# Reordered start-up of a fused adaLN block kernel: weight transposes interleaved with the first feature tiles, new PSUM bank assignment, reordered loads, merged norm-row moves

A Trainium2 kernel in raw Bass, reviewed for correctness before it was run.

## The reference

~~~python
import numpy as np
import jax
import jax.numpy as jnp
def _softmax(x, axis=-1):
    return jax.nn.softmax(x, axis=axis)
def _gelu(x):
    return jax.nn.gelu(x, approximate=True)
def _silu(x):
    return jax.nn.silu(x)
def _sigmoid(x):
    return jax.nn.sigmoid(x)
def _layernorm(x, axis=-1, eps=1e-05):
    m = jnp.mean(x, axis=axis, keepdims=True)
    v = jnp.var(x, axis=axis, keepdims=True)
    return (x - m) / jnp.sqrt(v + eps)
def _scatter_add(tgt, idx, src, axis=0):
    return tgt.at[idx].add(src)
def _segment_sum(src, seg, n):
    return jax.ops.segment_sum(src, seg, n)
kernel_name = 'mk_adaln_d1_jaxref_r4_d05638'
def setup_inputs(seed: int=0):
    np.random.seed(seed)
    _w = jnp.asarray
    def _L0_attn_setup():
        import jax, jax.numpy as jnp
        import numpy as np
        import math
        N_HEAD = 16
        EPS = 1e-06
        def _phi(x, omega):
            m = omega.shape[1]
            proj = jnp.einsum('bhtd,dm->bhtm', x, omega)
            norm_sq_half = 0.5 * jnp.sum(x * x, axis=-1, keepdims=True)
            return jnp.exp(proj - norm_sq_half) / math.sqrt(m)
        key = jax.random.key(seed)
        ks = jax.random.split(key, 4)
        B, T, C = (2, 256, 256)
        d_h, m = (C // N_HEAD, 128)
        x = jax.random.normal(ks[0], (B, T, C), dtype=jnp.float32)
        W_attn = jax.random.normal(ks[1], (C, 3 * C), dtype=jnp.float32) * (1.0 / math.sqrt(C))
        b_attn = jnp.zeros((3 * C,), dtype=jnp.float32)
        W_proj = jax.random.normal(ks[2], (C, C), dtype=jnp.float32) * (1.0 / math.sqrt(C))
        b_proj = jnp.zeros((C,), dtype=jnp.float32)
        omega = jax.random.normal(ks[3], (d_h, m), dtype=jnp.float32)
        return {'x': x, 'W_attn': W_attn, 'b_attn': b_attn, 'W_proj': W_proj, 'b_proj': b_proj, 'omega': omega}
    _L0_attn_in = _L0_attn_setup()
    def _L0_ffn_setup():
        import jax, jax.numpy as jnp
        import numpy as np
        TOP_K = 2
        key = jax.random.key(seed)
        ks = jax.random.split(key, 7)
        B_, S, D, F, E, R = (2, 512, 256, 1024, 4, 4)
        x = jax.random.normal(ks[0], (B_, S, D), dtype=jnp.float32)
        Wg = jax.random.normal(ks[1], (E, D), dtype=jnp.float32) * (1.0 / np.sqrt(D))
        bg = jnp.zeros((E,), dtype=jnp.float32)
        Wi = jax.random.normal(ks[2], (F, D), dtype=jnp.float32) * (1.0 / np.sqrt(D))
        Wo = jax.random.normal(ks[3], (D, F), dtype=jnp.float32) * (1.0 / np.sqrt(F))
        A = jax.random.normal(ks[4], (E, R, D), dtype=jnp.float32) * (1.0 / np.sqrt(D))
        Bm = jax.random.normal(ks[5], (E, F, R), dtype=jnp.float32) * 0.01
        return {'x': x, 'Wg': Wg, 'bg': bg, 'Wi': Wi, 'Wo': Wo, 'A': A, 'B': Bm}
    _L0_ffn_in = _L0_ffn_setup()
    _L0_c = _w((lambda *s: np.random.randn(*s).astype(np.float32) * 0.05)(2, 256))
    _L0_wmod = _w((lambda *s: np.random.randn(*s).astype(np.float32) * 0.05)(256, 6 * 256) * 256 ** (-0.5))
    _d = {'L0_attn_x': _L0_attn_in['x'], 'L0_attn_W_attn': _L0_attn_in['W_attn'], 'L0_attn_b_attn': _L0_attn_in['b_attn'], 'L0_attn_W_proj': _L0_attn_in['W_proj'], 'L0_attn_b_proj': _L0_attn_in['b_proj'], 'L0_attn_omega': _L0_attn_in['omega'], 'L0_ffn_Wg': _L0_ffn_in['Wg'], 'L0_ffn_bg': _L0_ffn_in['bg'], 'L0_ffn_Wi': _L0_ffn_in['Wi'], 'L0_ffn_Wo': _L0_ffn_in['Wo'], 'L0_ffn_A': _L0_ffn_in['A'], 'L0_ffn_B': _L0_ffn_in['B'], 'L0_c': _L0_c, 'L0_wmod': _L0_wmod}
    _x0 = _d['L0_attn_x']
    _d['L0_attn_x'] = jax.random.normal(jax.random.fold_in(jax.random.key(seed), 1), (2, 2048, 256), dtype=_x0.dtype)
    del _x0
    return _d
def reference(L0_attn_x, L0_attn_W_attn, L0_attn_b_attn, L0_attn_W_proj, L0_attn_b_proj, L0_attn_omega, L0_ffn_Wg, L0_ffn_bg, L0_ffn_Wi, L0_ffn_Wo, L0_ffn_A, L0_ffn_B, L0_c, L0_wmod):
    def _L0_attn_ref(x, W_attn, b_attn, W_proj, b_proj, omega):
        import jax, jax.numpy as jnp
        import numpy as np
        import math
        N_HEAD = 16
        EPS = 1e-06
        def _phi(x, omega):
            m = omega.shape[1]
            proj = jnp.einsum('bhtd,dm->bhtm', x, omega)
            norm_sq_half = 0.5 * jnp.sum(x * x, axis=-1, keepdims=True)
            return jnp.exp(proj - norm_sq_half) / math.sqrt(m)
        B, T, C = x.shape
        nh = N_HEAD
        d_h = C // nh
        qkv = x @ W_attn + b_attn
        q, k, v = jnp.split(qkv, 3, axis=-1)
        q = q.reshape(B, T, nh, d_h).transpose(0, 2, 1, 3)
        k = k.reshape(B, T, nh, d_h).transpose(0, 2, 1, 3)
        v = v.reshape(B, T, nh, d_h).transpose(0, 2, 1, 3)
        scale = 1.0 / math.sqrt(d_h)
        q = q * scale
        k = k * scale
        phi_q = _phi(q, omega)
        phi_k = _phi(k, omega)
        kv = phi_k[..., :, None] * v[..., None, :]
        S = jnp.cumsum(kv, axis=2)
        Z = jnp.cumsum(phi_k, axis=2)
        num = jnp.einsum('bhtm,bhtmd->bhtd', phi_q, S)
        den = jnp.einsum('bhtm,bhtm->bht', phi_q, Z)[..., None] + EPS
        y = num / den
        y = y.transpose(0, 2, 1, 3).reshape(B, T, C)
        return y @ W_proj + b_proj
    def _L0_ffn_ref(x, Wg, bg, Wi, Wo, A, B):
        import jax, jax.numpy as jnp
        import numpy as np
        TOP_K = 2
        E = Wg.shape[0]
        logits = jnp.einsum('bsd,ed->bse', x, Wg) + bg
        scores = jax.nn.softmax(logits, axis=-1)
        topv, topi = jax.lax.top_k(scores, TOP_K)
        w = jnp.sum(jax.nn.one_hot(topi, E, dtype=x.dtype) * topv[..., None], axis=-2)
        base = jnp.einsum('bsd,fd->bsf', x, Wi)
        lora_low = jnp.einsum('bsd,erd->bser', x, A)
        lora = jnp.einsum('bser,efr->bsef', lora_low, B)
        h = jax.nn.relu(base[:, :, None, :] + lora)
        expert_out = jnp.einsum('bsef,df->bsed', h, Wo)
        out = jnp.einsum('bse,bsed->bsd', w, expert_out)
        return out
    x = L0_attn_x
    mod = (_silu(L0_c) @ L0_wmod).reshape(L0_c.shape[0], 6, 1, -1)
    sa, ca, ga, sb, cb, gb = (mod[:, 0], mod[:, 1], mod[:, 2], mod[:, 3], mod[:, 4], mod[:, 5])
    ga = (2 * (ga >= 0) - 1) * jnp.maximum(jnp.abs(ga), 0.25)
    gb = (2 * (gb >= 0) - 1) * jnp.maximum(jnp.abs(gb), 0.25)
    h = _layernorm(x, axis=-1) * (1 + ca) + sa
    x = x + ga * _L0_attn_ref(h, L0_attn_W_attn, L0_attn_b_attn, L0_attn_W_proj, L0_attn_b_proj, L0_attn_omega)
    h = _layernorm(x, axis=-1) * (1 + cb) + sb
    x = x + gb * _L0_ffn_ref(h, L0_ffn_Wg, L0_ffn_bg, L0_ffn_Wi, L0_ffn_Wo, L0_ffn_A, L0_ffn_B)
    return x
_drawn_inputs = setup_inputs
def setup_inputs(seed=0):
    import zlib
    import numpy as np
    out = dict(_drawn_inputs(seed))
    spreads = {'L0_attn_b_attn': (0.0, 0.1), 'L0_attn_b_proj': (0.0, 0.1), 'L0_ffn_bg': (0.0, 0.1)}
    factors = {}
    for name, (base, spread) in spreads.items():
        noise = np.random.default_rng([zlib.crc32(name.encode()), seed]).standard_normal(out[name].shape)
        drawn = base * np.exp(spread * noise) if base else spread * noise
        out[name] = jnp.asarray(drawn.astype(out[name].dtype))
    for name, factor in factors.items():
        out[name] = (out[name] * factor).astype(out[name].dtype)
    return out
~~~

## The kernel before

This version passed the check below.

Parts that the change does not touch are left out, as marked.

~~~python
from contextlib import ExitStack
import concourse.bass as bass
from concourse import mybir
P = 128
B, SEQ, C = 2, 2048, 256
H, DH, M = 16, 16, 128
F, E, R = 1024, 4, 4
T = 512
NT = T // P
KT = C // P
FT = F // P
NB = B * SEQ // T
BLOCKS_PER_ROW = SEQ // T
PAIRS = H // 2
GROUP = 4
GROUPS = H // GROUP
VA = P // GROUP
PAIR_ROWS = 2 * DH
XROWS = 3 * PAIR_ROWS + 4
LORA = E * R
LROWS = 96
LOGIT_ROW = 96
EPS_LN = 1e-5
EPS_DEN = 1e-6 * M
Q_SCALE = DH ** -0.5
TILES = 6
PAD = -3.0e38
AHEAD = {0: 1, 1: 1, 2: 2, 3: 1, 5: 1, 6: 1, 7: 1, 8: 1, 9: 2, 10: 1}
assert sum(AHEAD.values()) == 2 * TILES
HALF = PAIRS // 2
# ... lines 31 to 33 left out
LORA_TILES = FT // 2
ALU = mybir.AluOpType
ACT = mybir.ActivationFunctionType
AX = mybir.AxisListType
F32 = mybir.dt.float32
F32R = mybir.dt.float32r
CONSTS = {"ident": P, "causal": P, "headsum": VA, "prio": E}
# ... lines 41 to 47 left out
def build(nc, x, w_attn, b_attn, w_proj, b_proj, omega, wg, bg, wi, wo, lora_a, lora_b, cond, wmod,
          consts, norm_rows, out, parts_out, norms_out):
    ctx = ExitStack()
    with ctx:
        def sb(name, shape, dt=F32):
            return ctx.enter_context(nc.sbuf_tensor(name, shape, dt))
        def sig(name, per=0):
            return Signal(ctx.enter_context(nc.semaphore(name)), per)
# ... lines 56 to 127 left out
        def bank(name):
            return ctx.enter_context(nc.psum_tensor(name, [P, 512], F32))
        ring = [bank(f"ring{i}") for i in range(4)]
        pa = [bank("pa0"), bank("pa1")]
        prod = ctx.enter_context(nc.psum_tensor("prod", [P, NT, 2, P], F32))
        pb = [prod[:, 2 * b:2 * b + 2].rearrange("p c k m -> p (c k m)") for b in range(2)]
        qk_bank = [pa[0], pa[1], ring[2], ring[3]]
        norm_bank = [pa[0], ring[0]]
        wo_bank, low_bank, lora_bank = [pa[0], pa[1], ring[0], ring[1]], ring[2], [ring[3], pa[0]]
        lead_bank = [pb[0], pb[1], pa[1], ring[0]]
        z_bank = [ring[3], ring[1], ring[0], ring[2]]
        score_bank = lambda q, a: (pa if q else pb)[a]
        proj_bank = lambda tile: pb[tile % 2] if tile < 2 * TILES else ring[tile % 4]
        ld_cond, ld_x, ld_const = sig("ld_cond"), sig("ld_x"), sig("ld_const")
        ld_mod = [sig("ld_mod0"), sig("ld_mod1")]
        ld_wa, ld_bias, ld_om, ld_wi, ld_wo = (sig("ld_" + x) for x in ("wa", "bias", "om", "wi", "wo"))
        ld_lora, ld_wp, ld_low = sig("ld_lora"), sig("ld_wp"), sig("ld_low")
        om_zero, om_high, om_done = sig("om_zero"), sig("om_high"), sig("om_done")
        set_const, set_silu, set_mod = (sig("set_" + x) for x in ("const", "silu", "mod"))
        wa_high, wa_low = sig("wa_high"), sig("wa_low")
        gates_sb, set_gate = sig("gates_sb"), sig("set_gate")
        set_act, mods_ps, gates_ps, set_pool = sig("set_act"), sig("mods_ps"), sig("gates_ps"), sig("set_pool")
        wp_done = sig("wp_done")
        bias_gated = sig("bias_gated")
        late_pe, late_vec, late_act = sig("late_pe"), sig("late_vec"), sig("late_act")
        x_loaded, tok_free = sig("x_loaded", 16), sig("tok_free", 1)
        ln1_vec, ln1_pool, hn_ready = sig("ln1_vec", 10), sig("ln1_pool", 2), sig("hn_ready", 4)
        hT_ps, hT_r, hT_parts = sig("hT_ps", 2), sig("hT_r", 4), sig("hT_parts", 2)
        qk_ps, sq_ready = sig("qk_ps", 4), sig("sq_ready", 4)
        qk_split = sig("qk_split", 4)
        norm_mm, norm_full, norm_split = sig("norm_mm", 2), sig("norm_full", 2), sig("norm_split", 2)
        qk_out = [sig(name, 4 * 16) for name in ("qk0_out", "qk1_out")]
        norm_out = [sig(name, 2 * 16) for name in ("norm0_out", "norm1_out")]
        moved = [sig(name, 7 * 16) for name in ("moved0", "moved1")]
        v_ps, v_done = sig("v_ps", 2), sig("v_done", 2)
        proj_ps, exp_done = sig("proj_ps", PAIRS * TILES), sig("exp_done", PAIRS * TILES)
        a_ps, am_done = sig("a_ps", H), sig("am_done", H)
        prod_ps, d_ps = sig("prod_ps", 2 * GROUPS), sig("d_ps", GROUPS)
        copied = [sig("copied0", GROUPS), sig("copied1", GROUPS)]
        s_step, read_ps = sig("s_step", (NT + 1) * GROUPS), sig("read_ps", GROUPS)
# ... lines 168 to 185 left out
        out_rows = out.rearrange("b (n t p) c -> (b n) p t c", p=P, t=NT)
        def block_rows(rows, n):
            return rows[n] if isinstance(n, int) else rows[bass.ds(n, 1)].rearrange("o p t c -> p (o t) c")
        def over_tiles(row, k):
            return row.rearrange("p (o w) -> p o w", o=1).broadcast_to([P, k, row.shape[1]])
        def lora_cols(tile, half):
# ... lines 192 to 196 left out
        def _(sp):
            def load(signal, *pairs):
                for dst, src in pairs:
                    sp.dma_start(dst, src, allow_slow_non_contiguous=True).then_inc(signal.sem, 16)
            row_bc = lambda ap, w: ap.rearrange("(o c) -> o c", o=1).broadcast_to([P, w])
            load(ld_cond, *((cT[:, k, :], cond[:, k * P:(k + 1) * P].rearrange("b p -> p b")) for k in range(KT)))
            load(ld_x, (tok[:], x_rows[0]))
            load(ld_const, (const[:], consts))
            w_rows = lambda w, k, cols: w[k * P:(k + 1) * P, cols]
            load(ld_mod[0], *((wmod_raw[0][k], w_rows(wmod, k, slice(0, 2 * C))) for k in range(KT)))
            load(ld_wa, *((wa_raw[k], w_rows(w_attn, k, slice(0, 3 * C))) for k in range(KT)))
            load(ld_bias, (qk_bias[:], b_attn[0:2 * C].rearrange("(j p) -> p j", p=P)))
            sp.wait_ge(om_zero.sem, 1)
            load(ld_om, *((om_f[k * PAIR_ROWS + a * DH:k * PAIR_ROWS + (a + 1) * DH, a * M:(a + 1) * M], omega)
                          for a in range(2) for k in range(3)))
            load(ld_om, (om_f[3 * PAIR_ROWS:XROWS, :], norm_rows))
            load(ld_mod[1], *((wmod_raw[1][k], w_rows(wmod, k, slice(2 * C, 6 * C))) for k in range(KT)))
            load(ld_bias, (v_bias[:], row_bc(b_attn[2 * C:3 * C], C)))
            load(ld_wi, *((wi_raw[k].rearrange("p (t d) -> p t d", t=FT // 2),
                           wi.rearrange("(k t p) d -> k p t d", k=2, p=P)[k]) for k in range(2)))
            load(ld_wo, *((wo_raw[k], w_rows(wo, k, slice(0, F))) for k in range(KT)))
            load(ld_lora, (lora_raw.rearrange("p t e r -> p e t r"), lora_b.rearrange("e (p t) r -> p e t r", p=P)))
            sp.wait_ge(set_pool.sem, 1)
            a_rows = lora_a.rearrange("e r d -> (e r) d")
            load(ld_low, *((low_raw[32 * q:32 * q + LORA, :], a_rows) for q in range(3)),
                 (low_raw[LOGIT_ROW:LOGIT_ROW + E, :], wg))
            load(ld_wp, (bp_row, row_bc(b_proj, C)), (wp, w_proj.rearrange("(k p) n -> p k n", p=P)),
# ... lines 224 to 226 left out
            def front_moves(n):
                def send(j):
                    wait(sp, qk_split, n, j + 1)
                    for part, src in enumerate((qk_r, qk_l)):
                        sp.dma_start(parts_out[part, j], src[:, j, :].bitcast(F32)).then_inc(qk_out[j // 2].sem, 16)
                for half in range(2):
                    send(2 * half)
                    send(2 * half + 1)
                    wait(sp, norm_split, n, half + 1)
                    rows = slice(2 * half * VA, 2 * (half + 1) * VA)
                    for part, src in enumerate((norm_r, norm_l)):
                        sp.dma_start(norms_out[part, rows], src[rows, :].bitcast(F32)).then_inc(norm_out[half].sem, 16)
                    wait(sp, qk_out[half], n, qk_out[half].per)
                    for copy, part in enumerate((0, 0, 1)):
                        src = parts_out[part, 2 * half:2 * half + 2].rearrange("k (i r) t -> r (k i) t", r=PAIR_ROWS)
                        sp.dma_start(xq[copy * PAIR_ROWS:(copy + 1) * PAIR_ROWS, half]
                                     .rearrange("r k i t -> r (k i) t").bitcast(F32), src).then_inc(moved[half].sem, 16)
                    wait(sp, norm_out[half], n, norm_out[half].per)
                    for part in range(2):
                        for a in range(2):
                            row = 3 * PAIR_ROWS + 2 * part + a
                            src = norms_out[part, rows].rearrange("(k r) t -> k r t", r=VA)[:, a * GROUP:(a + 1) * GROUP]
                            sp.dma_start(xq[row:row + 1, half].bitcast(F32),
                                         src.rearrange("(o k) i t -> o k i t", o=1)).then_inc(moved[half].sem, 16)
            def ffn_stores(n):
                dst = block_rows(out_rows, n)
                for b in range(2):
                    wait(sp, fin, n, b + 1)
                    sp.dma_start(dst[:, 2 * b:2 * b + 2, :],
                                 tg[:, b, :].rearrange("p (t c) -> p t c", t=2)).then_inc(out_done.sem, 16)
            front_moves(0)
            sp.wait_ge(wp_done.sem, B)
            sp.sem_inc(tok_free.sem, 1)
            sp.dma_start(xr[:], x_rows[0]).then_inc(xr_loaded.sem, 16)
            with sp.Fori(0, NB - 1) as i:
                wait(sp, tok_free, i, 1)
                sp.dma_start(tok[:], block_rows(x_rows, i + 1)).then_inc(x_loaded.sem, 16)
                front_moves(i + 1)
                ffn_stores(i)
                sp.dma_start(xr[:], block_rows(x_rows, i + 1)).then_inc(xr_loaded.sem, 16)
            ffn_stores(NB - 1)
            wait(sp, out_done, NB, out_done.per)
        @block.tensor
        def _(pe):
# ... lines 271 to 274 left out
            def setup_mods(step):
                pe.wait_ge(ld_mod[step].sem, 16 * KT)
                pe.wait_ge(set_silu.sem, 3)
                for m, which in enumerate((1, 0, 4, 3)):
# ... lines 279 to 283 left out
                            mm = pe.matmul(pa[0][:, col:col + B],
                                      wmod_raw[step][k][:, (which - 2 * step) * C + half * P:][:, 0:P],
                                      sT[:, k, :], start=k == 0, stop=k == KT - 1)
                mm.then_inc(mods_ps.sem, 1)
            def setup_gates():
                pe.wait_ge(set_silu.sem, 4)
                for which, dst in ((2, pb[0]), (5, pb[1])):
                    for b in range(B):
                        for k in range(KT):
                            mm = pe.matmul(dst[:, b * C:(b + 1) * C], s_rep[:, k, b, :],
                                           wmod_raw[1][k][:, (which - 2) * C:(which - 1) * C],
                                           start=k == 0, stop=k == KT - 1)
                    mm.then_inc(gates_ps.sem, 1)
# ... lines 297 to 302 left out
            def qk(n, j, ks=range(KT)):
# ... lines 304 to 309 left out
                if KT - 1 in ks:
                    mm.then_inc(qk_ps.sem, 1)
            def norms(n, half):
                wait(pe, sq_ready, n, 2 * half + 2)
                if half == 0:
                    wait(pe, qk_split, n, 1)
                for j in (2 * half, 2 * half + 1):
                    mm = pe.matmul(norm_bank[half][j * VA:(j + 1) * VA, :], headsum, qk_sq[:, j, :],
# ... lines 318 to 322 left out
                    tt = slice(t * P, (t + 1) * P)
                    for k in range(KT):
                        mm = split3(dst, h_r[:, k, tt], h_l[:, k, tt],
                                    wa_r[:, k, 2 * C:3 * C], wa_l[:, k, 2 * C:3 * C], k == 0, k == KT - 1)
                    if t % 2:
                        mm.then_inc(v_ps.sem, 1)
            def setup_late():
                pe.wait_ge(ld_wi.sem, 16 * 2)
                wait(pe, norm_split, 0, 2)
                wait(pe, qk_split, 0, 4)
                for k in range(KT):
                    for half in range(2):
                        for t in range(4):
                            mm = pe.transpose(ring[2 * k + half][:, t * P:(t + 1) * P],
                                              wi_raw[half][:, t * C + k * P:t * C + (k + 1) * P], ident)
                        mm.then_inc(late_pe.sem, 1)
                pe.wait_ge(ld_wo.sem, 16 * KT)
                pe.wait_ge(set_mod.sem, 4)
                for q in range(4):
                    if q >= 2:
                        pe.wait_ge(late_vec.sem, q - 1)
                    for t in range(2):
                        for k in range(KT):
                            f = (2 * q + t) * P
                            mm = pe.transpose(wo_bank[q][:, (t * KT + k) * P:(t * KT + k + 1) * P],
                                              wo_raw[k][:, f:f + P], ident)
                    mm.then_inc(late_pe.sem, 1)
                pe.wait_ge(ld_low.sem, 16 * 4)
                pe.wait_ge(late_vec.sem, 3)
                for k in range(KT):
                    mm = pe.transpose(low_bank[:, k * P:(k + 1) * P], low_raw[:, k * P:(k + 1) * P], ident)
                mm.then_inc(late_pe.sem, 1)
                pe.wait_ge(set_pool.sem, 9)
                for half, src in enumerate((mk1, mk2)):
                    pe.wait_ge(late_vec.sem, 4 + half)
                    for t in range(LORA_TILES):
                        mm = pe.transpose(lora_bank[half][0:LROWS, t * P:(t + 1) * P], src[:, t, :], ident)
                    mm.then_inc(late_pe.sem, 1)
            def features(n, p, tiles=range(TILES), lead=False):
                for k in tiles:
                    tile = p * TILES + k
                    dst = lead_bank[tile % 4] if lead else proj_bank(tile)
                    if tile == 0:
                        wait(pe, moved[0], n, moved[0].per)
                    if tile == PAIRS // 2 * TILES:
                        wait(pe, moved[1], n, moved[1].per)
                    if lead and tile >= 4:
                        wait(pe, exp_done, n, tile - 3)
                    if not lead and 2 <= tile < 2 * TILES:
                        wait(pe, exp_done, n, tile - 1)
                    if tile >= 2 * TILES + 4:
                        wait(pe, exp_done, n, tile - 3)
                    if k < 4:
                        mm = pe.matmul(dst[:], omega_x[:, k // 2 * M:(k // 2 + 1) * M], xq[:, p // HALF, k % 2, p % HALF, :],
# ... lines 377 to 383 left out
            def scores(n, q, a):
                if q:
                    wait(pe, exp_done, n, q * TILES + 2 * a + 2)
                if q == 0:
                    wait(pe, exp_done, n, 2 * TILES)
                if q == 1:
                    wait(pe, scaled, n, 2 * a + 2)
# ... lines 391 to 397 left out
            def products(n, gr):
                if gr == 0:
                    wait(pe, v_done, n, 2)
                else:
                    wait(pe, y_step, n, 3 * gr)
                wait(pe, am_done, n, GROUP * (gr + 1))
                wait(pe, exp_done, n, 2 * TILES * (gr + 1))
                for c in range(NT):
                    for j in range(GROUP):
# ... lines 407 to 428 left out
                for c in range(NT):
                    mm = pe.transpose(prod[:, c, 0, :], oT_sb[:, c, :], ident)
                mm.then_inc(o_ps.sem, 1)
            def attend(n, front_next):
                scores(n, 0, 0)
                scores(n, 0, 1)
                features(n, 2, range(4))
                scores(n, 1, 0)
                features(n, 2, range(4, TILES))
                scores(n, 1, 1)
                features(n, 3, range(4))
                for gr in range(GROUPS):
                    more = gr + 1 < GROUPS
# ... lines 442 to 470 left out
                    elif more and front_next:
                        wait(pe, exp_done, n, PAIRS * TILES)
                        transpose1(n + 1)
            def y_transpose(n):
# ... lines 475 to 479 left out
            def projection(n, front_next):
                wait(pe, yT_done, n, KT)
                pe.wait_ge(wp_done.sem, B)
                if front_next:
                    wait(pe, qk_split, n + 1, 2)
                    wait(pe, norm_split, n + 1, 1)
                row = n // BLOCKS_PER_ROW
                for t in range(NT):
# ... lines 488 to 502 left out
            def ffn_head(n, front_next):
# ... lines 504 to 523 left out
                if front_next:
                    wait(pe, norm_split, n + 1, 2)
                base(n, 2)
                wait(pe, low_high, n, 1)
# ... lines 528 to 538 left out
            def experts(n, front_next):
# ... lines 540 to 542 left out
                for f in range(FT + 3):
                    if f < FT:
# ... lines 545 to 547 left out
                        pe.matmul(z_bank[f % 4][:], lora_w[:, w], low1, start=False,
                                  stop=True).then_inc(z1_ps.sem, 1)
                    if f == 0:
                        wait(pe, rt, n, 22)
# ... lines 552 to 554 left out
                    if 1 <= f <= FT:
# ... lines 556 to 559 left out
                        pe.matmul(z_bank[(f - 1) % 4][:], lora_w[:, w], low2, start=False, stop=True,
                                  skip_group_check=True).then_inc(z2_ps.sem, 1)
                    if front_next:
                        for _ in range(AHEAD.get(f, 0)):
# ... lines 564 to 578 left out
            pe.wait_ge(wa_low.sem, KT)
            pe.wait_ge(set_mod.sem, 2)
            for k in range(KT):
                for j in range(2):
                    qk(0, j, [k])
            qk(0, 2)
            norms(0, 0)
            qk(0, 3)
            norms(0, 1)
            pe.wait_ge(wa_low.sem, 2 * KT)
            values(0)
            wait(pe, qk_split, 0, 4)
            wait(pe, norm_split, 0, 1)
            setup_mods(1)
            wait(pe, v_done, 0, 2)
            setup_gates()
            setup_late()
            pe.wait_ge(om_done.sem, 1)
            pe.wait_ge(gates_sb.sem, 2)
            pe.wait_ge(late_vec.sem, 8)
            features(0, 0, lead=True)
            features(0, 1, lead=True)
            pe.wait_ge(late_act.sem, 11)
            pe.wait_ge(late_vec.sem, 10)
            def after_attend(n, front_next):
                if front_next:
                    qk(n + 1, 3, [0])
                    norms(n + 1, 0)
                y_transpose(n)
                if front_next:
# ... lines 609 to 622 left out
        def _(act):
            def setup():
                act.wait_ge(ld_cond.sem, 16 * KT)
                act.activation(sT[:], cT[:], ACT.Exp, scale=-1.0).then_inc(set_act.sem, 1)
                act.wait_ge(ld_wa.sem, 16 * KT)
                qk, v = slice(0, 2 * C), slice(2 * C, 3 * C)
                for k in range(KT):
                    act.activation(wa_r[:, k, qk], wa_raw[k][:, qk], ACT.Copy, scale=Q_SCALE).then_inc(wa_high.sem, 1)
                for k in range(KT):
                    act.activation(wa_r[:, k, v], wa_raw[k][:, v], ACT.Copy).then_inc(wa_high.sem, 1)
            def setup_bias():
                act.wait_ge(ld_bias.sem, 16 * 2)
                act.activation(qk_bias[:], qk_bias[:], ACT.Copy, scale=Q_SCALE).then_inc(set_act.sem, 1)
            def setup_gates():
                for q, dst in enumerate((ga_rows, gb_rows)):
                    act.wait_ge(gates_ps.sem, q + 1)
                    act.activation(dst, pb[q].rearrange("p (b c) -> p b c", b=B), ACT.Copy).then_inc(gates_sb.sem, 1)
            def front_hT(n):
                wait(act, mod1_set, n, 1)
                for k in range(KT):
                    wait(act, hT_ps, n, k + 1)
                    for dst in (h_f, h_r):
                        act.activation(dst[:, k, :], ring[k][:], ACT.Identity, bias=mod1_now[:, KT + k:KT + k + 1],
                                       scale=mod1_now[:, k:k + 1]).then_inc(hT_r.sem, 1)
            def front_qk(n, j):
# ... lines 648 to 650 left out
                act.activation(qk_sq[:, j, :], qk_bank[j][:], ACT.Square,
                               bias=qk_bias[:, col:col + 1]).then_inc(sq_ready.sem, 1)
            def front_norm(n, half):
                wait(act, norm_mm, n, half + 1)
                rows = slice(2 * half * VA, 2 * (half + 1) * VA)
                act.activation(norm_r[rows], norm_bank[half][rows], ACT.Copy).then_inc(norm_full.sem, 1)
            def setup_late():
                for q in range(4):
                    act.wait_ge(late_pe.sem, q + 1)
                    w = slice(q % 2 * T, (q % 2 + 1) * T)
                    act.activation(wi_r[:, q // 2, w], ring[q][:], ACT.Copy).then_inc(late_act.sem, 1)
                for q in range(4):
                    act.wait_ge(late_pe.sem, 5 + q)
                    act.activation(wo_r[:, 2 * q:2 * q + 2, :].rearrange("p t c -> p (t c)"), wo_bank[q][:],
                                   ACT.Copy).then_inc(late_act.sem, 1)
                act.wait_ge(late_pe.sem, 9)
                act.activation(low_t[:].rearrange("p k m -> p (k m)"), low_bank[:, 0:KT * P],
                               ACT.Copy).then_inc(late_act.sem, 1)
                for half in range(2):
                    act.wait_ge(late_pe.sem, 10 + half)
                    act.activation(lora_cols(lora_w[:], half), lora_bank[half][0:LROWS, :].rearrange("r (t p) -> r t p", p=P),
                                   ACT.Copy).then_inc(late_act.sem, 1)
            def features(n, q, tiles, lead=False):
                for k in tiles:
                    tile = q * TILES + k
# ... lines 676 to 683 left out
                    else:
                        dst = (phq[:, slot, 2 * (q % 2) + k // 2, :], phkT[:, q % 2, k // 2, :])[k % 2]
                        src = bank_of[:]
                    act.activation(dst, src, ACT.Exp).then_inc(exp_done.sem, 1)
            def attend(n, front_next):
                features(n, 2, range(TILES))
                for gr in range(GROUPS):
# ... lines 691 to 694 left out
                    act.activation(prod_sb[:, 0:2].rearrange("p c k m -> p (c k m)"), pb[0],
                                   ACT.Copy).then_inc(copied[0].sem, 1)
                    if ahead < PAIRS:
                        features(n, ahead, range(4, TILES))
# ... lines 699 to 702 left out
            def y_copy(n):
                for k in range(KT):
                    wait(act, yT_ps, n, k + 1)
                    act.activation(yT[:, k, :], ring[k][:], ACT.Copy).then_inc(yT_done.sem, 1)
            def ffn(n, front_next):
                wait(act, ln2_pool, n, 2)
# ... lines 709 to 715 left out
                for k in range(KT):
                    wait(act, h2_full[k], n, 1)
                    act.activation(h_r[:, k, :], h_f[:, k, :], ACT.Copy).then_inc(h2_r.sem, 1)
                wait(act, lg_ps, n, 1)
                act.activation(lg, ring[2][:], ACT.Copy).then_inc(lg_done.sem, 1)
                act.activation(low.bitcast(F32R), ring[2][0:LROWS, :], ACT.Copy).then_inc(low_high.sem, 1)
                wait(act, rt, n, 10)
                act.activation(exo[:], ex[:], ACT.Exp).then_inc(rt_exp.sem, 1)
                tile = 0
                for f in range(FT + 3):
# ... lines 726 to 730 left out
                    if f == 0:
                        wait(act, rho_ps, n, 1)
                        act.activation(rho, pa[1][:], ACT.Copy).then_inc(rho_done.sem, 1)
                    for _ in range(AHEAD.get(f, 0) if front_next else 0):
                        features(n + 1, tile // TILES, [tile % TILES])
                        tile += 1
                    if 1 <= f <= FT:
# ... lines 738 to 742 left out
                        if k >= 3:
                            wait(act, wo_mm, n, k - 2)
                        act.activation(g_r[:, k % 3, :], g[:, k % 4, :], ACT.Copy).then_inc(g_high.sem, 1)
            setup()
            setup_bias()
            front_hT(0)
            act.wait_ge(set_act.sem, 2)
            for half in range(2):
                front_qk(0, 2 * half)
                front_qk(0, 2 * half + 1)
                front_norm(0, half)
            setup_gates()
            setup_late()
            features(0, 0, range(TILES), lead=True)
            features(0, 1, range(TILES), lead=True)
            def after_attend(n, front_next):
                if front_next:
                    front_qk(n + 1, 0)
                    front_qk(n + 1, 1)
                    front_norm(n + 1, 0)
                y_copy(n)
                if front_next:
# ... lines 765 to 774 left out
        def _(dve):
# ... lines 776 to 805 left out
            def setup_omega():
                low = slice(PAIR_ROWS, 2 * PAIR_ROWS)
                dve.wait_ge(ld_om.sem, 16 * 7)
                dve.tensor_copy(omega_x[:], om_f).then_inc(om_high.sem, 1)
                dve.wait_ge(om_high.sem, 1)
                dve.tensor_tensor(omega_x[low, :], om_f[low, :], omega_x[low, :].bitcast(F32),
                                  ALU.subtract).then_inc(om_done.sem, 1)
            def setup_wa(cols):
                for k in range(KT):
                    dve.wait_ge(wa_high.sem, (k if cols == 0 else KT + k) + 1)
                    w = slice(0, 2 * C) if cols == 0 else slice(2 * C, 3 * C)
                    if cols == 0:
# ... lines 818 to 826 left out
            def aggregate(n, vec):
# ... lines 828 to 831 left out
                dve.tensor_scalar(neg_mean[:], mv[:, :, 0], -1.0, None, ALU.mult).then_inc(vec.sem, 1)
            def normalize_apply(n, src, pool, ready):
                wait(dve, pool, n, 1)
                for t in range(NT if src is tok else 2):
# ... lines 836 to 852 left out
            def split_h(n, rounded, per, parts, ks=range(KT)):
                for k in ks:
                    wait(dve, rounded, n, per * (k + 1))
                    dve.tensor_tensor(h_l[:, k, :], h_f[:, k, :], h_r[:, k, :].bitcast(F32),
                                      ALU.subtract).then_inc(parts.sem, 1)
            def split_qk(n, j):
                wait(dve, sq_ready, n, j + 1)
                col = j % 2 * 2 + j // 2
                dve.scalar_tensor_tensor(qk_l[:, j, :], qk_bank[j][:], qk_bias[:, col:col + 1],
                                         qk_r[:, j, :].bitcast(F32), ALU.add, ALU.subtract).then_inc(qk_split.sem, 1)
            def split_norm(n, half):
                wait(dve, norm_full, n, half + 1)
                rows = slice(2 * half * VA, 2 * (half + 1) * VA)
                dve.tensor_tensor(norm_l[rows], norm_bank[half][rows], norm_r[rows].bitcast(F32),
                                  ALU.subtract).then_inc(norm_split.sem, 1)
            def values(n, halves=range(2)):
                for b in halves:
                    wait(dve, v_ps, n, b + 1)
                    dve.tensor_tensor(v_ones[:, 2 * b:2 * b + 2, :, 0:DH],
                                      pb[b].rearrange("p (t h d) -> p t h d", t=2, d=DH),
                                      over_tiles(v_bias[:], 2).rearrange("p t (h d) -> p t h d", d=DH),
                                      ALU.add).then_inc(v_done.sem, 1)
            def setup_late():
                for q in range(4):
                    dve.wait_ge(late_act.sem, q + 1)
                    w = slice(q % 2 * T, (q % 2 + 1) * T)
                    dve.tensor_tensor(wi_l[:, q // 2, w], ring[q][:], wi_r[:, q // 2, w].bitcast(F32),
                                      ALU.subtract).then_inc(late_vec.sem, 1)
                for q in range(4):
                    dve.wait_ge(late_act.sem, 5 + q)
                    two = slice(2 * q, 2 * q + 2)
                    dve.tensor_tensor(wo_l[:, two, :].rearrange("p t c -> p (t c)"), wo_bank[q][:],
                                      wo_r[:, two, :].rearrange("p t c -> p (t c)").bitcast(F32),
                                      ALU.subtract).then_inc(late_vec.sem, 1)
                for half in range(2):
                    dve.wait_ge(late_act.sem, 10 + half)
                    dve.tensor_tensor(lora_cols(lora_w[32:64], half),
                                      lora_bank[half][32:64, :].rearrange("r (t p) -> r t p", p=P),
                                      lora_cols(lora_w[32:64].bitcast(F32), half), ALU.subtract).then_inc(late_vec.sem, 1)
            def causal_scores(n, q, a):
                wait(dve, a_ps, n, 2 * q + a + 1)
                dve.tensor_tensor(am[:, 2 * (q % 2) + a, :].rearrange("p (c t) -> p c t", c=NT),
# ... lines 895 to 957 left out
            def residual(n):
                wait(dve, xr_biased, n, 1)
                for b in range(2):
                    wait(dve, prj_ps, n, b + 1)
                    two = xr[:, 2 * b:2 * b + 2, :].rearrange("p t c -> p (t c)")
                    dve.tensor_tensor(two, pa[b][:], two, ALU.add).then_inc(x2_step.sem, 1)
                    wait(dve, x2_step, n, b + 1)
                    for t in (2 * b, 2 * b + 1):
# ... lines 966 to 1040 left out
            def finish(n):
                wait(dve, wo_mm, n, FT)
                for t in range(NT):
                    dve.scalar_tensor_tensor(tg[:, t // 2, t % 2 * C:(t % 2 + 1) * C],
# ... lines 1045 to 1064 left out
            normalize_apply(0, tok, ln1_pool, hn_ready)
            setup_mods(0)
            setup_wa(0)
            split_h(0, hT_r, 2, hT_parts)
            setup_wa(1)
            setup_omega()
            for half in range(2):
                split_qk(0, 2 * half)
                split_qk(0, 2 * half + 1)
                split_norm(0, half)
            dve.wait_ge(ld_bias.sem, 16 * 2)
            values(0)
            setup_mods(1)
            setup_late()
            dve.wait_ge(ld_wp.sem, 16 * 3)
            dve.wait_ge(bias_gated.sem, 1)
            def after_attend(n, front_next):
                if front_next:
                    split_norm(n + 1, 0)
# ... lines 1084 to 1103 left out
        def _(pool):
# ... lines 1105 to 1108 left out
            def setup_lora():
                pool.wait_ge(ld_lora.sem, 16)
                pool.wait_ge(set_pool.sem, 3)
                for half, mk in enumerate((mk1, mk2)):
                    for q in range(3):
                        pool.tensor_copy(mk[:, :, 32 * q:32 * q + LORA].rearrange("p t (e r) -> p t e r", r=R),
                                         lora_raw[:, LORA_TILES * half:LORA_TILES * (half + 1)])\
                            .then_inc(set_pool.sem, 1)
            def gate(q, rows):
                pool.wait_ge(gates_sb.sem, q + 1)
                pool.tensor_scalar(half_sign, rows, 0.0, 0.5, ALU.is_ge, ALU.subtract).then_inc(set_gate.sem, 1)
                pool.wait_ge(set_gate.sem, 4 * q + 1)
                pool.tensor_tensor(rows, rows, half_sign, ALU.mult).then_inc(set_gate.sem, 1)
                pool.wait_ge(set_gate.sem, 4 * q + 2)
                pool.tensor_scalar(rows, rows, 0.125, 4.0, ALU.max, ALU.mult).then_inc(set_gate.sem, 1)
                pool.wait_ge(set_gate.sem, 4 * q + 3)
                pool.tensor_tensor(rows, rows, half_sign, ALU.mult).then_inc(set_gate.sem, 1)
                pool.wait_ge(set_gate.sem, 4 * q + 4)
            def gate_bias():
# ... lines 1128 to 1141 left out
            def attend(n, front_next):
                row = n // BLOCKS_PER_ROW
                src = mod2[:, row, 0:2 * C] if isinstance(n, int) else \
                    mod2[:, bass.ds(row, 1), 0:2 * C].rearrange("p o c -> p (o c)")
                pool.tensor_copy(mod2_now[:], src).then_inc(mod2_set.sem, 1)
                if front_next:
                    rstd_of(n + 1, ln1_vec, ln1_pool)
            def residual(n):
                wait(pool, xr_loaded, n, 16)
                wait(pool, mod2_set, n, 1)
                two = xr[:]
                pool.tensor_tensor(two, two, over_tiles(bpg_now, NT), ALU.add).then_inc(xr_biased.sem, 1)
            setup()
            pool.wait_ge(set_const.sem, 1)
# ... lines 1156 to 1186 left out
_INS = ['L0_attn_x', 'L0_attn_W_attn', 'L0_attn_b_attn', 'L0_attn_W_proj', 'L0_attn_b_proj', 'L0_attn_omega',
        'L0_ffn_Wg', 'L0_ffn_bg', 'L0_ffn_Wi', 'L0_ffn_Wo', 'L0_ffn_A', 'L0_ffn_B', 'L0_c', 'L0_wmod',
        'consts', 'norm_rows']
def kernel(**inputs):
# ... lines 1191 to 1196 left out
    for name in _INS:
        a = np.ascontiguousarray(inputs[name])
        arrays[f"in_{name}"] = a
        args.append(nc.dram_tensor(f"in_{name}", a.shape, mybir.dt.from_np(a.dtype), kind="ExternalInput").ap())
    out = nc.dram_tensor("out_x", (B, SEQ, C), F32, kind="ExternalOutput").ap()
    parts_out = nc.dram_tensor("qk_parts", (2, 4, P, T), F32, kind="Internal").ap()
    norms_out = nc.dram_tensor("norm_parts", (2, P, T), F32, kind="Internal").ap()
# ... lines 1204 to 1207 left out
~~~

## The change

The change shortens the start-up before the first attention block. Feature tiles for the first two head pairs start as soon as their operands land, and the transposes of `wi`, `wo`, the low-rank and LoRA weights fill the gaps. Gates, lead features and late transposes get a new PSUM bank assignment, and VectorE now does the whole `wi` rounding split so ScalarE is free for the exponentials. The two bias loads get their own semaphores, the omega loads move behind the big weights, and each pair of norm-row DMAs becomes one two-row DMA.

~~~diff
--- before.py
+++ after.py
@@ -132,16 +132,18 @@
         prod = ctx.enter_context(nc.psum_tensor("prod", [P, NT, 2, P], F32))
         pb = [prod[:, 2 * b:2 * b + 2].rearrange("p c k m -> p (c k m)") for b in range(2)]
         qk_bank = [pa[0], pa[1], ring[2], ring[3]]
         norm_bank = [pa[0], ring[0]]
-        wo_bank, low_bank, lora_bank = [pa[0], pa[1], ring[0], ring[1]], ring[2], [ring[3], pa[0]]
-        lead_bank = [pb[0], pb[1], pa[1], ring[0]]
+        lead_bank = [pb[0], pb[1], ring[2], ring[3]]
+        gate_bank = [pa[1], ring[1]]
+        late_bank = [ring[0], pa[0], ring[1], pa[1]]
+        low_bank, lora_bank = ring[2], [ring[3], ring[0]]
         z_bank = [ring[3], ring[1], ring[0], ring[2]]
         score_bank = lambda q, a: (pa if q else pb)[a]
         proj_bank = lambda tile: pb[tile % 2] if tile < 2 * TILES else ring[tile % 4]
         ld_cond, ld_x, ld_const = sig("ld_cond"), sig("ld_x"), sig("ld_const")
         ld_mod = [sig("ld_mod0"), sig("ld_mod1")]
-        ld_wa, ld_bias, ld_om, ld_wi, ld_wo = (sig("ld_" + x) for x in ("wa", "bias", "om", "wi", "wo"))
+        ld_wa, ld_qkb, ld_vb, ld_om, ld_wi, ld_wo = (sig("ld_" + x) for x in ("wa", "qkb", "vb", "om", "wi", "wo"))
         ld_lora, ld_wp, ld_low = sig("ld_lora"), sig("ld_wp"), sig("ld_low")
         om_zero, om_high, om_done = sig("om_zero"), sig("om_high"), sig("om_done")
         set_const, set_silu, set_mod = (sig("set_" + x) for x in ("const", "silu", "mod"))
         wa_high, wa_low = sig("wa_high"), sig("wa_low")
@@ -149,17 +151,18 @@
         set_act, mods_ps, gates_ps, set_pool = sig("set_act"), sig("mods_ps"), sig("gates_ps"), sig("set_pool")
         wp_done = sig("wp_done")
         bias_gated = sig("bias_gated")
         late_pe, late_vec, late_act = sig("late_pe"), sig("late_vec"), sig("late_act")
+        wi_high = sig("wi_high")
         x_loaded, tok_free = sig("x_loaded", 16), sig("tok_free", 1)
         ln1_vec, ln1_pool, hn_ready = sig("ln1_vec", 10), sig("ln1_pool", 2), sig("hn_ready", 4)
         hT_ps, hT_r, hT_parts = sig("hT_ps", 2), sig("hT_r", 4), sig("hT_parts", 2)
         qk_ps, sq_ready = sig("qk_ps", 4), sig("sq_ready", 4)
         qk_split = sig("qk_split", 4)
         norm_mm, norm_full, norm_split = sig("norm_mm", 2), sig("norm_full", 2), sig("norm_split", 2)
         qk_out = [sig(name, 4 * 16) for name in ("qk0_out", "qk1_out")]
         norm_out = [sig(name, 2 * 16) for name in ("norm0_out", "norm1_out")]
-        moved = [sig(name, 7 * 16) for name in ("moved0", "moved1")]
+        moved = [sig(name, 5 * 16) for name in ("moved0", "moved1")]
         v_ps, v_done = sig("v_ps", 2), sig("v_done", 2)
         proj_ps, exp_done = sig("proj_ps", PAIRS * TILES), sig("exp_done", PAIRS * TILES)
         a_ps, am_done = sig("a_ps", H), sig("am_done", H)
         prod_ps, d_ps = sig("prod_ps", 2 * GROUPS), sig("d_ps", GROUPS)
@@ -204,18 +207,18 @@
             load(ld_const, (const[:], consts))
             w_rows = lambda w, k, cols: w[k * P:(k + 1) * P, cols]
             load(ld_mod[0], *((wmod_raw[0][k], w_rows(wmod, k, slice(0, 2 * C))) for k in range(KT)))
             load(ld_wa, *((wa_raw[k], w_rows(w_attn, k, slice(0, 3 * C))) for k in range(KT)))
-            load(ld_bias, (qk_bias[:], b_attn[0:2 * C].rearrange("(j p) -> p j", p=P)))
+            load(ld_qkb, (qk_bias[:], b_attn[0:2 * C].rearrange("(j p) -> p j", p=P)))
+            load(ld_mod[1], *((wmod_raw[1][k], w_rows(wmod, k, slice(2 * C, 6 * C))) for k in range(KT)))
+            load(ld_vb, (v_bias[:], row_bc(b_attn[2 * C:3 * C], C)))
+            load(ld_wi, *((wi_raw[k].rearrange("p (t d) -> p t d", t=FT // 2),
+                           wi.rearrange("(k t p) d -> k p t d", k=2, p=P)[k]) for k in range(2)))
+            load(ld_wo, *((wo_raw[k], w_rows(wo, k, slice(0, F))) for k in range(KT)))
             sp.wait_ge(om_zero.sem, 1)
             load(ld_om, *((om_f[k * PAIR_ROWS + a * DH:k * PAIR_ROWS + (a + 1) * DH, a * M:(a + 1) * M], omega)
                           for a in range(2) for k in range(3)))
             load(ld_om, (om_f[3 * PAIR_ROWS:XROWS, :], norm_rows))
-            load(ld_mod[1], *((wmod_raw[1][k], w_rows(wmod, k, slice(2 * C, 6 * C))) for k in range(KT)))
-            load(ld_bias, (v_bias[:], row_bc(b_attn[2 * C:3 * C], C)))
-            load(ld_wi, *((wi_raw[k].rearrange("p (t d) -> p t d", t=FT // 2),
-                           wi.rearrange("(k t p) d -> k p t d", k=2, p=P)[k]) for k in range(2)))
-            load(ld_wo, *((wo_raw[k], w_rows(wo, k, slice(0, F))) for k in range(KT)))
             load(ld_lora, (lora_raw.rearrange("p t e r -> p e t r"), lora_b.rearrange("e (p t) r -> p e t r", p=P)))
             sp.wait_ge(set_pool.sem, 1)
             a_rows = lora_a.rearrange("e r d -> (e r) d")
             load(ld_low, *((low_raw[32 * q:32 * q + LORA, :], a_rows) for q in range(3)),
@@ -242,13 +245,12 @@
                         sp.dma_start(xq[copy * PAIR_ROWS:(copy + 1) * PAIR_ROWS, half]
                                      .rearrange("r k i t -> r (k i) t").bitcast(F32), src).then_inc(moved[half].sem, 16)
                     wait(sp, norm_out[half], n, norm_out[half].per)
                     for part in range(2):
-                        for a in range(2):
-                            row = 3 * PAIR_ROWS + 2 * part + a
-                            src = norms_out[part, rows].rearrange("(k r) t -> k r t", r=VA)[:, a * GROUP:(a + 1) * GROUP]
-                            sp.dma_start(xq[row:row + 1, half].bitcast(F32),
-                                         src.rearrange("(o k) i t -> o k i t", o=1)).then_inc(moved[half].sem, 16)
+                        row = 3 * PAIR_ROWS + 2 * part
+                        src = norms_out[part, rows].rearrange("(k r) t -> k r t", r=VA)[:, 0:2 * GROUP]
+                        sp.dma_start(xq[row:row + 2, half].bitcast(F32),
+                                     src.rearrange("k (a i) t -> a k i t", a=2)).then_inc(moved[half].sem, 16)
             def ffn_stores(n):
                 dst = block_rows(out_rows, n)
                 for b in range(2):
                     wait(sp, fin, n, b + 1)
@@ -286,9 +288,9 @@
                                       sT[:, k, :], start=k == 0, stop=k == KT - 1)
                 mm.then_inc(mods_ps.sem, 1)
             def setup_gates():
                 pe.wait_ge(set_silu.sem, 4)
-                for which, dst in ((2, pb[0]), (5, pb[1])):
+                for which, dst in ((2, gate_bank[0]), (5, gate_bank[1])):
                     for b in range(B):
                         for k in range(KT):
                             mm = pe.matmul(dst[:, b * C:(b + 1) * C], s_rep[:, k, b, :],
                                            wmod_raw[1][k][:, (which - 2) * C:(which - 1) * C],
@@ -325,37 +327,40 @@
                         mm = split3(dst, h_r[:, k, tt], h_l[:, k, tt],
                                     wa_r[:, k, 2 * C:3 * C], wa_l[:, k, 2 * C:3 * C], k == 0, k == KT - 1)
                     if t % 2:
                         mm.then_inc(v_ps.sem, 1)
-            def setup_late():
+            def setup_wi(k):
                 pe.wait_ge(ld_wi.sem, 16 * 2)
-                wait(pe, norm_split, 0, 2)
-                wait(pe, qk_split, 0, 4)
-                for k in range(KT):
-                    for half in range(2):
-                        for t in range(4):
-                            mm = pe.transpose(ring[2 * k + half][:, t * P:(t + 1) * P],
-                                              wi_raw[half][:, t * C + k * P:t * C + (k + 1) * P], ident)
-                        mm.then_inc(late_pe.sem, 1)
+                if k == 0:
+                    wait(pe, norm_split, 0, 2)
+                    pe.wait_ge(set_mod.sem, 4)
+                else:
+                    pe.wait_ge(gates_sb.sem, 2)
+                for half in range(2):
+                    for t in range(4):
+                        mm = pe.transpose(late_bank[2 * k + half][:, t * P:(t + 1) * P],
+                                          wi_raw[half][:, t * C + k * P:t * C + (k + 1) * P], ident)
+                    mm.then_inc(late_pe.sem, 1)
+            def setup_wo():
                 pe.wait_ge(ld_wo.sem, 16 * KT)
-                pe.wait_ge(set_mod.sem, 4)
                 for q in range(4):
-                    if q >= 2:
-                        pe.wait_ge(late_vec.sem, q - 1)
+                    pe.wait_ge(late_vec.sem, q + 1)
                     for t in range(2):
                         for k in range(KT):
                             f = (2 * q + t) * P
-                            mm = pe.transpose(wo_bank[q][:, (t * KT + k) * P:(t * KT + k + 1) * P],
+                            mm = pe.transpose(late_bank[q][:, (t * KT + k) * P:(t * KT + k + 1) * P],
                                               wo_raw[k][:, f:f + P], ident)
                     mm.then_inc(late_pe.sem, 1)
+            def setup_low():
                 pe.wait_ge(ld_low.sem, 16 * 4)
-                pe.wait_ge(late_vec.sem, 3)
+                wait(pe, exp_done, 0, 2 * TILES)
                 for k in range(KT):
                     mm = pe.transpose(low_bank[:, k * P:(k + 1) * P], low_raw[:, k * P:(k + 1) * P], ident)
                 mm.then_inc(late_pe.sem, 1)
                 pe.wait_ge(set_pool.sem, 9)
                 for half, src in enumerate((mk1, mk2)):
-                    pe.wait_ge(late_vec.sem, 4 + half)
+                    if half == 1:
+                        pe.wait_ge(late_vec.sem, 5)
                     for t in range(LORA_TILES):
                         mm = pe.transpose(lora_bank[half][0:LROWS, t * P:(t + 1) * P], src[:, t, :], ident)
                     mm.then_inc(late_pe.sem, 1)
             def features(n, p, tiles=range(TILES), lead=False):
@@ -431,8 +436,10 @@
                 mm.then_inc(o_ps.sem, 1)
             def attend(n, front_next):
                 scores(n, 0, 0)
                 scores(n, 0, 1)
+                pe.wait_ge(late_act.sem, 7)
+                pe.wait_ge(late_vec.sem, 10)
                 features(n, 2, range(4))
                 scores(n, 1, 0)
                 features(n, 2, range(4, TILES))
                 scores(n, 1, 1)
@@ -583,24 +590,25 @@
                     qk(0, j, [k])
             qk(0, 2)
             norms(0, 0)
             qk(0, 3)
-            norms(0, 1)
             pe.wait_ge(wa_low.sem, 2 * KT)
             values(0)
+            norms(0, 1)
             wait(pe, qk_split, 0, 4)
             wait(pe, norm_split, 0, 1)
             setup_mods(1)
+            setup_gates()
+            pe.wait_ge(om_done.sem, 1)
             wait(pe, v_done, 0, 2)
-            setup_gates()
-            setup_late()
-            pe.wait_ge(om_done.sem, 1)
-            pe.wait_ge(gates_sb.sem, 2)
-            pe.wait_ge(late_vec.sem, 8)
-            features(0, 0, lead=True)
-            features(0, 1, lead=True)
-            pe.wait_ge(late_act.sem, 11)
-            pe.wait_ge(late_vec.sem, 10)
+            features(0, 0, range(4), lead=True)
+            setup_wi(0)
+            features(0, 0, range(4, TILES), lead=True)
+            features(0, 1, range(2), lead=True)
+            setup_wi(1)
+            features(0, 1, range(2, TILES), lead=True)
+            setup_wo()
+            setup_low()
             def after_attend(n, front_next):
                 if front_next:
                     qk(n + 1, 3, [0])
                     norms(n + 1, 0)
@@ -630,14 +638,14 @@
                     act.activation(wa_r[:, k, qk], wa_raw[k][:, qk], ACT.Copy, scale=Q_SCALE).then_inc(wa_high.sem, 1)
                 for k in range(KT):
                     act.activation(wa_r[:, k, v], wa_raw[k][:, v], ACT.Copy).then_inc(wa_high.sem, 1)
             def setup_bias():
-                act.wait_ge(ld_bias.sem, 16 * 2)
+                act.wait_ge(ld_qkb.sem, 16)
                 act.activation(qk_bias[:], qk_bias[:], ACT.Copy, scale=Q_SCALE).then_inc(set_act.sem, 1)
             def setup_gates():
                 for q, dst in enumerate((ga_rows, gb_rows)):
                     act.wait_ge(gates_ps.sem, q + 1)
-                    act.activation(dst, pb[q].rearrange("p (b c) -> p b c", b=B), ACT.Copy).then_inc(gates_sb.sem, 1)
+                    act.activation(dst, gate_bank[q][:].rearrange("p (b c) -> p b c", b=B), ACT.Copy).then_inc(gates_sb.sem, 1)
             def front_hT(n):
                 wait(act, mod1_set, n, 1)
                 for k in range(KT):
                     wait(act, hT_ps, n, k + 1)
@@ -655,14 +663,10 @@
                 rows = slice(2 * half * VA, 2 * (half + 1) * VA)
                 act.activation(norm_r[rows], norm_bank[half][rows], ACT.Copy).then_inc(norm_full.sem, 1)
             def setup_late():
                 for q in range(4):
-                    act.wait_ge(late_pe.sem, q + 1)
-                    w = slice(q % 2 * T, (q % 2 + 1) * T)
-                    act.activation(wi_r[:, q // 2, w], ring[q][:], ACT.Copy).then_inc(late_act.sem, 1)
-                for q in range(4):
                     act.wait_ge(late_pe.sem, 5 + q)
-                    act.activation(wo_r[:, 2 * q:2 * q + 2, :].rearrange("p t c -> p (t c)"), wo_bank[q][:],
+                    act.activation(wo_r[:, 2 * q:2 * q + 2, :].rearrange("p t c -> p (t c)"), late_bank[q][:],
                                    ACT.Copy).then_inc(late_act.sem, 1)
                 act.wait_ge(late_pe.sem, 9)
                 act.activation(low_t[:].rearrange("p k m -> p (k m)"), low_bank[:, 0:KT * P],
                                ACT.Copy).then_inc(late_act.sem, 1)
@@ -751,11 +755,11 @@
                 front_qk(0, 2 * half)
                 front_qk(0, 2 * half + 1)
                 front_norm(0, half)
             setup_gates()
-            setup_late()
             features(0, 0, range(TILES), lead=True)
             features(0, 1, range(TILES), lead=True)
+            setup_late()
             def after_attend(n, front_next):
                 if front_next:
                     front_qk(n + 1, 0)
                     front_qk(n + 1, 1)
@@ -873,20 +877,22 @@
                                       over_tiles(v_bias[:], 2).rearrange("p t (h d) -> p t h d", d=DH),
                                       ALU.add).then_inc(v_done.sem, 1)
             def setup_late():
                 for q in range(4):
-                    dve.wait_ge(late_act.sem, q + 1)
+                    dve.wait_ge(late_pe.sem, q + 1)
                     w = slice(q % 2 * T, (q % 2 + 1) * T)
-                    dve.tensor_tensor(wi_l[:, q // 2, w], ring[q][:], wi_r[:, q // 2, w].bitcast(F32),
+                    dve.tensor_copy(wi_r[:, q // 2, w], late_bank[q][:]).then_inc(wi_high.sem, 1)
+                    dve.wait_ge(wi_high.sem, q + 1)
+                    dve.tensor_tensor(wi_l[:, q // 2, w], late_bank[q][:], wi_r[:, q // 2, w].bitcast(F32),
                                       ALU.subtract).then_inc(late_vec.sem, 1)
                 for q in range(4):
-                    dve.wait_ge(late_act.sem, 5 + q)
+                    dve.wait_ge(late_act.sem, q + 1)
                     two = slice(2 * q, 2 * q + 2)
-                    dve.tensor_tensor(wo_l[:, two, :].rearrange("p t c -> p (t c)"), wo_bank[q][:],
+                    dve.tensor_tensor(wo_l[:, two, :].rearrange("p t c -> p (t c)"), late_bank[q][:],
                                       wo_r[:, two, :].rearrange("p t c -> p (t c)").bitcast(F32),
                                       ALU.subtract).then_inc(late_vec.sem, 1)
                 for half in range(2):
-                    dve.wait_ge(late_act.sem, 10 + half)
+                    dve.wait_ge(late_act.sem, 6 + half)
                     dve.tensor_tensor(lora_cols(lora_w[32:64], half),
                                       lora_bank[half][32:64, :].rearrange("r (t p) -> r t p", p=P),
                                       lora_cols(lora_w[32:64].bitcast(F32), half), ALU.subtract).then_inc(late_vec.sem, 1)
             def causal_scores(n, q, a):
@@ -1067,14 +1073,16 @@
             setup_wa(0)
             split_h(0, hT_r, 2, hT_parts)
             setup_wa(1)
             setup_omega()
-            for half in range(2):
-                split_qk(0, 2 * half)
-                split_qk(0, 2 * half + 1)
-                split_norm(0, half)
-            dve.wait_ge(ld_bias.sem, 16 * 2)
+            split_qk(0, 0)
+            split_qk(0, 1)
+            split_norm(0, 0)
+            split_qk(0, 2)
+            split_qk(0, 3)
+            dve.wait_ge(ld_vb.sem, 16)
             values(0)
+            split_norm(0, 1)
             setup_mods(1)
             setup_late()
             dve.wait_ge(ld_wp.sem, 16 * 3)
             dve.wait_ge(bias_gated.sem, 1)
~~~

## The check

The check is the build for the chip, then a run in the instruction-level simulator with its race detector on. The run must end, and the outputs must be finite and agree with the reference within bounds. The ways it can end:

A. it passes
B. a data race: two accesses to the same memory (SBUF, PSUM or DRAM) that nothing orders, a PSUM bank conflict among them
C. a semaphore race: a wait that different increments can meet, or an increment or clear that is not ordered with a wait and can change what the wait sees
D. deadlock or hang: instructions wait on each other for ever, whether the build finds the cycle, the simulator stops, or the run times out
E. NaN or inf turns up in an output or on the way
F. wrong values: finite, but they differ from the reference by more than the check allows
G. a read of memory that was never written or still holds another tile's data, or an access out of bounds
H. the build refuses the kernel: no space, an operand or instruction that the hardware rules do not allow, or a check of the builder such as low-precision accumulation
I. the chip stops the program with an error

## The review, before the run

**PSUM banks, in PE order.** The PSUM page of the Trainium skill makes two engines on one bank and quadrant an error, so each reuse needs an ordering wait.
- `setup_mods(1)` writes pa0 after `wait(pe, norm_split, 0, 1)`, so the last reader of `norm_bank[0]` is done.
- Gates write pa1 and ring1. pa1 is covered by `wait(pe, qk_split, 0, 4)`. ring1 last held hT, which ScalarE read before the qk products existed.
- Lead tiles use pb0, pb1, ring2 and ring3. `v_done` 2 covers pb, and `qk_split` 4 covers the rings. From tile 4 on, `exp_done >= tile - 3` is exactly the previous user of a four-bank rotation.
- `setup_wi(0)` uses ring0 after `norm_split` 2 and pa0 after `set_mod` 4.
- `setup_wi(1)` uses ring1 and pa1 after `gates_sb` 2.
- `setup_wo` refills bank q after `late_vec >= q + 1`. That count follows the VectorE subtract, which itself waits on the copy through `wi_high`.
- `setup_low` uses ring2 and ring3 after `exp_done` 12. The second LoRA half uses ring0 after `late_vec` 5, the first `wo` subtract.
- The first attention scores use pb after `exp_done` 12. Tiles 12–15 (ring) and the q=1 scores (pa) come after `late_act` 7 and `late_vec` 10.

**Counts.**
- `late_pe` is 4 wi + 4 wo + 1 low + 2 LoRA = 11. VectorE waits for 1–4, and ScalarE for 5–8, 9, 10 and 11.
- `late_act` is 4 + 1 + 2 = 7. VectorE waits for 1–4, then 6 and 7, correctly skipping 5 (low).
- `late_vec` is 4 + 4 + 2 = 10.
- The two constant waits inside `attend` equal final values, so they pass at once on later trips.
- `moved` gets three copies plus two norm DMAs per half, 5 × 16, matching the new `per`.
- `ld_qkb` and `ld_vb` each count one DMA and are waited at 16. The DMA page of the skill says only the full increment means the data landed, and that is what is waited for.

**Deadlock.**
- VectorE now runs `values(0)` before `split_norm(0, 1)`, and PE issues `values(0)` before `norms(0, 1)`, so the orders agree.
- ScalarE runs gates, twelve exponentials, then late copies. Besides their own loads, PE's `wi` and `wo` transposes need only VectorE, gates already evacuated, or exponentials already fed.
- The last LoRA half needs `late_act` 1, which ScalarE reaches after tile 11. PE has issued that tile by then.
- SP's `om_zero` wait sits later but depends on nothing downstream. No cycle was found.

**Merged norm DMA.** The old source row is `a * GROUP + i`. The new `"k (a i) t -> a k i t"` gives the same row for a=0,1, landing on partitions `row` and `row + 1`. Destination shape is [2, 2, 4, 512]. The LoRA load already uses four-dimensional patterns.

**Numerics and layout.** `late_bank[2 * k + half]` maps to `wi_r[:, q // 2, w]` as before. VectorE rounding into the F32R tile has a precedent in `omega_x`. PE uses `wi_r` only after `late_vec` 10.

**Least trusted place.** The SBUF definitions are not shown. `wi_raw`, `wo_raw`, `low_raw` and `mk1/mk2` look like views, perhaps into buffers used later. Before, ScalarE passed `late_pe` 11 before writing `phq` and `phkT` for pairs 0 and 1. Now those exponentials run while PE still has raw weights to transpose. If a raw weight lives in the feature buffers, that is an SBUF race. VectorE's attention writes and ScalarE's later ones still follow the late work, so homes in `am` or `g` would remain safe. Moving loads ahead of `om_zero` carries a smaller risk of the same kind. A hidden use of `ld_bias`, or of the old `late_act` total, would also fail, but all shown uses were updated.

Chances: A 0.66, B 0.19, C 0.02, D 0.04, E 0.01, F 0.03, G 0.02, H 0.03, I 0.00.

Forecast: A

## The result

The version passed the check. It also gave the right result on a Trainium2 chip.

## Why

The check passed with its race detector on. The shown code explains the ordering for most of the riskiest places.

**Lead tiles against late transposes.** PE issues four lead tiles, then `setup_wi(0)`. The new `lead_bank = [pb[0], pb[1], ring[2], ring[3]]` is disjoint from `late_bank = [ring[0], pa[0], ring[1], pa[1]]`, so the interleaving needs no wait between the two sets. Keeping the old lead list would have put tile 3 in ring0. `setup_wi(0)` writes ring0 after waiting only for `ld_wi`, `norm_split` and `set_mod`, so nothing would have held it until ScalarE's exponential had read tile 3.

**Gates.** They moved from pb to pa1 and ring1. The wait `wait(pe, qk_split, 0, 4)` frees pa1, and ring1 was read as hT before the qk products. `setup_wi(1)` refills both banks behind `pe.wait_ge(gates_sb.sem, 2)`. That wait names the order directly. Lead tiles 4 to 7, which PE issues before it, already wait for exponentials that ScalarE runs after its gate copies, so in this order it backs up an ordering that exists.

**The wi split.** VectorE is now the only reader of the four wi banks. `dve.wait_ge(wi_high.sem, q + 1)` orders its rounded copy before the subtract, and `late_vec` counts the subtract. PE's `pe.wait_ge(late_vec.sem, q + 1)` therefore means that bank q has been fully read. A Trainium skill page, "VectorE: DVE Perf Modes", says that back-to-back Vector instructions do not make a read after write safe. Dropping the `wi_high` wait would have left that hazard.

**Low and LoRA banks.** Lead tiles 10 and 11 lie in ring2 and ring3, as 10 % 4 = 2 and 11 % 4 = 3. `wait(pe, exp_done, 0, 2 * TILES)` is satisfied only after all twelve exponentials, so both banks are free. The second LoRA half goes to ring0 after `late_vec` 5. That is the first wo subtract, and it follows ScalarE's copy of the same bank through `late_act` 1.

**Entering attention.** `features` has no exponential wait for tiles 12 to 15, since its conditions cover tiles 2 to 11 and tiles from 16 on. These four tiles go to ring0 to ring3, which the late work has just used. The waits `pe.wait_ge(late_act.sem, 7)` and `pe.wait_ge(late_vec.sem, 10)` close this. The scores issued before them use pb, which `exp_done` 12 covers. Omitting the two waits would have let tile 12 overwrite the second LoRA half in ring0.

**Counts.** `late_pe` reaches 4 + 4 + 1 + 2 = 11, `late_act` 4 + 1 + 2 = 7, and `late_vec` 4 + 4 + 2 = 10. Every shown wait fits these totals. Each half of `moved` receives three copies and two norm moves, 5 × 16 = 80. A value left at 7 × 16 = 112 would probably have stalled PE in the first block, because the next block's moves need further PE work.

**Bias loads.** Each now has its own semaphore, so `act.wait_ge(ld_qkb.sem, 16)` can be met only by its own DMA. Lowering the wait to 16 on the shared `ld_bias` would have let increments of both loads meet it.

**Order.** PE issues `values(0)` before `norms(0, 1)`, and VectorE now reads them in that order. On ScalarE the exponentials come before `setup_late()`, and PE issues all twelve lead tiles before `setup_wo()`. The shown waits form no cycle.

**Merged norm move.** `"k (a i) t -> a k i t"` selects source row a · 4 + i, as the two separate moves did.

**Not settled.** The homes of `wi_raw`, `wo_raw`, `low_raw`, `mk1` and `mk2` are in left-out lines. The pass shows that no harmful overlap with the earlier exponentials or the reordered loads was found, but not whether their buffers are shared. The counterfactuals above were not run.

## On a chip

A simulator pass leaves open whether real timing, PSUM collisions and DMA completion behave as modelled; here the version also gave the right result on a chip. The PSUM skill page says that on a chip a collision mostly corrupts the data read and ends the run with an error status. Nothing shown tells how many chip runs were made or how fast the version was.

## The review in hindsight

The forecast was right. The deciding step was the walk through the PSUM banks in PE order. It gave nearly every reuse a named wait (ring1 under the gates was argued from data order), including "Tiles 12–15 (ring) and the q=1 scores (pa) come after `late_act` 7 and `late_vec` 10", a place where `features` itself has no exponential wait. The semaphore totals 11, 7 and 10 and the 5 × 16 of `moved` closed the counting risk.

The place it trusted least, raw weights possibly sharing storage with `phq` or `phkT`, depends on left-out definitions. Leaving a chance on B for it was fair; the run found no race there.

One small gap concerns the wi split: the review says `late_vec` follows "the copy through `wi_high`" but does not say that this same-engine wait is itself required. The conclusion does not change.

## What to carry to other kernels

When set-up work is interleaved with the first tiles of the main loop, list every PSUM bank with its last reader and find the wait that covers the next writer, especially where the loop's own guards skip its first tiles. Recount each semaphore whose increments moved to another engine or whose DMAs were merged, at both ends. When a DMA's wait is to be released earlier than that of another load, give it its own semaphore. Also check whether SBUF buffers share storage, since moving a producer earlier can remove an ordering that was never written as a wait.
